# A change to a kernel

A Trainium2 kernel in Tile for eight cores. Each change is traced through the code before it is run; then its result is given, and at the end why.

## The inputs

From the reference program:

~~~python
kernel_name = 'mk_xattn_seq_d1_seqx_r4_64a91f'
~~~

The reference program's inputs, by name, type and shape, before any split over the cores:

~~~text
x: bfloat16 [16, 112, 320]
ctx_2048: bfloat16 [16, 375, 512]
fside_S_0: bfloat16 [112]
L0_xattn_W_q: bfloat16 [320, 320]
L0_xattn_W_k: bfloat16 [512, 320]
L0_xattn_W_v: bfloat16 [512, 320]
L0_xattn_W_k_ip: bfloat16 [512, 320]
L0_xattn_W_v_ip: bfloat16 [512, 320]
L0_xattn_W_out: bfloat16 [320, 320]
L0_xattn_b_out: bfloat16 [320]
~~~

## The kernel

This version passes the check below.

~~~python
from contextlib import ExitStack
from concourse import mybir
from concourse.bass import ds
from concourse.bass_primitives import MemoryType
from concourse.libnrt import (
    PhysicalAddress,
    get_dma_mask_from_physical,
    logical_to_physical_core_id,
)
F32 = mybir.dt.float32
BF = mybir.dt.bfloat16
ACT = mybir.ActivationFunctionType
ALU = mybir.AluOpType
AX = mybir.AxisListType
ET = mybir.EngineType
S, C, E, H, DH, T, NIP = 112, 320, 512, 20, 16, 371, 4
TB = 124
NT = (124, 124, 123)
VW_ = 21
CH = 4
CW = CH * S
CS = (128, 128, 64)
LSC = 2.0 ** 20
ZLO, ZHI = 2.0 ** -12, 2.0 ** 24
HC = C // 2
GROUPS = [list(range(8))]
def input_shard_spec():
    b8 = ("core_a", "core_b", "hbm")
    return {"x": (b8, None, None), "ctx_2048": (b8, None, None)}
def kernel(tc, ins, outs):
    nc = tc.nc
    x, ctx, fside = ins["x"], ins["ctx_2048"], ins["fside_S_0"]
    W = {k: ins["L0_xattn_" + k] for k in ("W_q", "W_k", "W_v", "W_k_ip", "W_v_ip", "W_out", "b_out")}
    out = outs[0]
    PE, V, A, G, SP = nc.tensor, nc.vector, nc.scalar, nc.gpsimd, nc.sync
    with ExitStack() as st:
        sb = st.enter_context(tc.sbuf_pool(name="sb", bufs=1))
        ps_s = st.enter_context(tc.psum_pool(name="ps_s", bufs=2))
        ps_y = st.enter_context(tc.psum_pool(name="ps_y", bufs=4))
        def t(shape, dt, name):
            return sb.tile(shape, dt, name=name)
        def bank(kind, shape, dt=F32):
            return {"s": ps_s, "y": ps_y}[kind].tile(shape, dt, name=kind)
        cx = [t([TB, 3, E], BF, f"cx{b}") for b in range(2)]
        ip_sb = t([8, E], BF, "ip_sb")
        wk = t([128, 4, C], BF, "wk")
        wv = t([128, 4, C + 8], BF, "wv")
        wki = t([128, 4, C], BF, "wki")
        wvi = t([128, 4, C], BF, "wvi")
        wq = t([128, 3, C], BF, "wq")
        wo = t([128, 3, C], BF, "wo")
        x_sb = t([S, 2, C], BF, "x_sb")
        fs_b = t([S, 1], BF, "fs_b")
        fs = t([S, 1], F32, "fs")
        wz = t([128, 512], BF, "wz")
        ident = t([128, 128], BF, "ident")
        m8 = t([128, 8], F32, "m8")
        m2 = t([128, 2], F32, "m2")
        sel = t([128, CH, CH], BF, "sel")
        NPT, NPR = 4, 3
        PT = [t([TB, 3, CW + 16], BF, f"PT{i}") for i in range(NPT)]
        PR = [t([TB, 3, CW + 16], BF, f"PR{i}") for i in range(NPR)]
        kT = [t([128, 3, 3 * TB + 4], BF, f"kT{b}") for b in range(2)]
        qb = [t([128, 3, 2, S], BF, f"qb{b}") for b in range(2)]
        va = [t([TB, 3, H, VW_], BF, f"va{b}") for b in range(2)]
        gat = [t([S, 7, C], BF, f"gat{b}") for b in range(2)]
        cT = [t([128, 4, 3 * TB], BF, f"cT{b}") for b in range(2)]
        U = [[t([TB, 3 * TB], BF, f"U{b}{i}") for i in range(3)] for b in range(2)]
        xT = t([128, 3, 2 * S], BF, "xT")
        qT = t([128, 3, 2 * S], BF, "qT")
        ipn = t([8, E], BF, "ipn")
        sq = t([8, E], F32, "sq")
        n2 = t([8, 1], F32, "n2")
        ipT = t([128, 4, 8], BF, "ipT")
        bdk = t([128, 3, 2, 8, 4], BF, "bdk")
        bdv = t([128, 3, 2, 8, 4], BF, "bdv")
        RW = CH * VW_ + CH
        rs = t([S, 10, RW], F32, "rs")
        w = [t([S, H], F32, f"w{b}") for b in range(2)]
        ez = [t([S, H], F32, f"ez{b}") for b in range(2)]
        rz = [t([S, H], F32, f"rz{b}") for b in range(2)]
        at = [t([S, H, DH], BF, f"at{b}") for b in range(2)]
        aT = [t([128, 3, S], BF, f"aT{b}") for b in range(2)]
        aip = t([S, 2, 80], F32, "aip")
        VWt = [t([97, C], BF, f"VW{b}") for b in range(2)]
        pbT = [t([97, S], BF, f"pbT{b}") for b in range(2)]
        zc = t([S, 10, CH], F32, "zc")
        zi = t([S, 10, CH], BF, "zi")
        zn = t([1, 10 * CH], F32, "zn")
        zs = t([1, 1], F32, "zs")
        ones = t([S, 1], BF, "ones")
        mr = t([S, CH], F32, "mr")
        pf = t([S, CH, T], BF, "pf")
        pts = t([TB, CH, 3, S], BF, "pts")
        kst = t([DH, CH, T + 1], BF, "kst")
        qst = t([DH, CH, S], BF, "qst")
        cxs = t([TB, 2, 3, E], BF, "cxs")
        vas = t([TB, 2, 3, H, VW_], BF, "vas")
        sqs = t([S, E], BF, "sqs")
        nst = t([S, CH], F32, "nst")
        pbx = t([80, S], BF, "pbx")
        nq = t([S, 10, CH], F32, "nq")
        dr = st.enter_context(tc.tile_pool(name="dr", bufs=1, space=MemoryType.DRAM))
        kd = dr.tile([2 * C, T + 1], BF, name="kd")
        qd = dr.tile([2 * C, S], BF, name="qd")
        osb = [t([S, C], BF, f"osb{b}") for b in range(2)]
        oview = out.rearrange("(r b) s c -> b s r c", b=2)
        def w512(w):
            return w[:, :].rearrange("(k p) c -> p k c", p=128)
        R = {}
        held = {}
        def setup():
            cv = [ctx[b, 0:372, :].rearrange("(p j) e -> p j e", j=3) for b in range(2)]
            A.preload_act_table_set("natural_log_exp_and_others")
            SP.dma_start(out=cx[0][:, 0, :], in_=cv[0][:, 0, :])
            SP.dma_start(out=cx[0][:, 1:3, :], in_=cv[0][:, 1:3, :])
            SP.dma_start(out=x_sb[:, 0, :], in_=x[0, :, :])
            SP.dma_start(out=wq[:, 0:2, :], in_=W["W_q"][0:256, :].rearrange("(k p) c -> p k c", p=128))
            SP.dma_start(out=wq[0:64, 2, :], in_=W["W_q"][256:320, :])
            for b in range(2):
                SP.dma_start(out=ip_sb[4 * b:4 * b + 4, :], in_=ctx[b, 371:375, :])
            SP.dma_start(out=wk[:], in_=w512(W["W_k"]))
            SP.dma_start(out=x_sb[:, 1, :], in_=x[1, :, :])
            SP.dma_start(out=wv[:, :, 0:C], in_=w512(W["W_v"]))
            SP.dma_start(out=cx[1][:], in_=cv[1])
            SP.dma_start(out=wki[:], in_=w512(W["W_k_ip"]))
            SP.dma_start(out=wvi[:], in_=w512(W["W_v_ip"]))
            SP.dma_start(out=wo[:, 0:2, :], in_=W["W_out"][0:256, :].rearrange("(k p) c -> p k c", p=128))
            SP.dma_start(out=wo[0:64, 2, :], in_=W["W_out"][256:320, :])
            V.memset(wz[:], 0.0)
            pz = bank("y", [128, 512])
            for _ in range(4):
                PE.matmul(pz[:], lhsT=wz[:, 0:128], rhs=wz[:], start=True, stop=True)
            G.memset(wq[64:128, 2, :].bitcast(F32), 0.0)
            G.memset(xT[64:128, 2, :].bitcast(F32), 0.0)
            G.memset(ident[:], 1.0)
            G.affine_select(out=ident[:], in_=ident[:], pattern=[[-1, 128]], compare_op=ALU.is_equal,
                            fill=0.0, base=0, channel_multiplier=1)
            G.memset(m8[:], DH ** -0.5)
            G.affine_select(out=m8[:], in_=m8[:], pattern=[[-16, 8]], compare_op=ALU.is_ge,
                            fill=0.0, base=0, channel_multiplier=1)
            G.affine_select(out=m8[:], in_=m8[:], pattern=[[16, 8]], compare_op=ALU.is_ge,
                            fill=0.0, base=15, channel_multiplier=-1)
            V.tensor_reduce(out=m2[:], in_=m8[:].rearrange("p (k s) -> p s k", s=2), axis=AX.X, op=ALU.add)
            G.dma_start(out=fs_b[:], in_=fside[:].unsqueeze(1))
            for b in range(2):
                G.memset(VWt[b][64:96, :].bitcast(F32), 0.0)
                G.memset(pbT[b][64:96, :].bitcast(F32), 0.0)
                G.memset(pbT[b][96:97, :], 1.0)
                G.dma_start(out=VWt[b][96:97, :], in_=W["b_out"][:].unsqueeze(0))
            for p_ in PT + PR:
                G.memset(p_[:, :, CW:CW + 16], 0.0)
            for b in range(2):
                G.memset(va[b][:, :, :, 16:17], 1.0)
                G.memset(kT[b][:, :, 3 * TB:], 0.0)
            G.memset(ones[:], 1.0)
            G.memset(sel[:], 0.0)
            G.memset(sel[:].rearrange("p a b -> p (a b)")[:, 0:CH * CH:CH + 1], 1.0)
            held["cc"] = st.enter_context(tc.collective(replica_groups=GROUPS, shared_outs=[g[:] for g in gat], sems=3))
            G.tensor_copy(out=fs[:], in_=fs_b[:])
        def ctr_half(b, pc, half, js=(0, 1, 2)):
            for j in js:
                for k in (2 * half, 2 * half + 1):
                    PE.transpose(pc[half][:, k % 2, j * TB:(j + 1) * TB], cx[b][:, j, 128 * k:128 * (k + 1)], ident[0:TB, 0:TB])
        def cev(b, pc, half, eng):
            (V.tensor_copy if eng is V else A.copy)(out=cT[b][:, 2 * half:2 * half + 2, :], in_=pc[half][:])
        def xtrans(b, kind="y"):
            bs = slice(b * S, (b + 1) * S)
            px = bank(kind, [128, 3, S], BF)
            for k in range(3):
                PE.transpose(px[0:CS[k], k, :], x_sb[:, b, 128 * k:128 * k + CS[k]], ident[0:S, 0:S])
            V.tensor_copy(out=xT[:, 0:2, bs], in_=px[:, 0:2, :])
            V.tensor_copy(out=xT[0:64, 2, bs], in_=px[0:64, 2, :])
        def qproj(b, kind="y"):
            bs = slice(b * S, (b + 1) * S)
            pq = bank(kind, [128, 3, S])
            for i in range(3):
                for k in range(3):
                    PE.matmul(pq[0:CS[i], i, :], lhsT=wq[:, k, 128 * i:128 * i + CS[i]], rhs=xT[:, k, bs],
                              start=k == 0, stop=k == 2)
            A.copy(out=qT[:, 0:2, bs], in_=pq[:, 0:2, :])
            A.copy(out=qT[0:64, 2, bs], in_=pq[0:64, 2, :])
        def qblk(b, eng, i0, i1):
            bs = slice(b * S, (b + 1) * S)
            n, m = CS[i0], i1 - i0
            eng.tensor_tensor(out=qb[b][0:n, i0:i1], in0=qT[0:n, i0:i1, bs].unsqueeze(2).broadcast_to([n, m, 2, S]),
                              in1=m2[0:n, :].unsqueeze(1).unsqueeze(3).broadcast_to([n, m, 2, S]), op=ALU.mult)
        def kproj(b, i, kind="y"):
            pk = bank(kind, [128, 420])[:, 0:3 * TB]
            for k in range(4):
                PE.matmul(pk[0:CS[i]], lhsT=wk[:, k, 128 * i:128 * i + CS[i]], rhs=cT[b][:, k, :], start=k == 0, stop=k == 3)
            A.copy(out=kT[b][0:CS[i], i, 0:3 * TB], in_=pk[0:CS[i]])
        def gram(b, i, kind="y"):
            pg = held["pg", b, i] = bank(kind, [TB, 3 * TB])
            for k in range(4):
                PE.matmul(pg[:, i * TB:], lhsT=cT[b][:, k, i * TB:(i + 1) * TB], rhs=cT[b][:, k, i * TB:], start=k == 0, stop=k == 3)
        def gevac(b, i):
            pg = held["pg", b, i]
            V.tensor_copy(out=U[b][i][:, i * TB:(i + 1) * TB], in_=pg[:, i * TB:(i + 1) * TB])
            if i < 2:
                A.mul(out=U[b][i][:, (i + 1) * TB:], in_=pg[:, (i + 1) * TB:], mul=2.0)
        def gram_(b, i):
            gram(b, i)
            gevac(b, i)
        def vproj(b, j, kind="y"):
            pv = bank(kind, [TB, C + 8])
            for k in range(4):
                PE.matmul(pv[:], lhsT=cT[b][:, k, j * TB:(j + 1) * TB], rhs=wv[:, k, :], start=k == 0, stop=k == 3)
            A.copy(out=va[b][:, j, :, 0:16], in_=pv[:, 0:C].rearrange("p (h d) -> p h d", d=16))
            V.tensor_copy(out=va[b][:, j, :, 17:21], in_=pv[:, C + 4 * b:C + 4 * b + 4].unsqueeze(1).broadcast_to([TB, H, 4]))
        def ip_sq():
            A.activation(out=sq[:], in_=ip_sb[:], func=ACT.Square, accum_out=n2[:])
        def ip_ln():
            V.tensor_scalar(out=n2[:], in0=n2[:], scalar1=1e-24, scalar2=None, op0=ALU.max)
            A.activation(out=n2[:], in_=n2[:], func=ACT.Ln, scale=LSC)
            A.activation(out=n2[:], in_=n2[:], func=ACT.Exp, scale=-0.5)
        def ip_nrm():
            V.tensor_scalar(out=ipn[:], in0=ip_sb[:], scalar1=n2[:], scalar2=0.5 * LSC, op0=ALU.mult, op1=ALU.mult)
        def ip_trans(kind="y"):
            pt = bank(kind, [128, 8, 8], BF)
            for k in range(4):
                PE.transpose(pt[:, k, :], ip_sb[:, 128 * k:128 * (k + 1)], ident[0:8, 0:8])
                PE.transpose(pt[:, 4 + k, :], ipn[:, 128 * k:128 * (k + 1)], ident[0:8, 0:8])
            V.tensor_copy(out=wv[:, :, C:C + 8], in_=pt[:, 4:8, :])
            V.tensor_copy(out=ipT[:], in_=pt[:, 0:4, :])
        def ip_kv(wt, bd, kind="y"):
            pk = bank(kind, [128, 3, 2, 4])
            for i in range(3):
                for k in range(4):
                    PE.matmul(pk[0:CS[i], i], lhsT=wt[:, k, 128 * i:128 * i + CS[i]], rhs=ipT[:, k, :], start=k == 0, stop=k == 3)
            for i in range(3):
                n, nh = CS[i], CS[i] // 16
                V.tensor_tensor(out=bd[0:n, i, :, 0:nh, :], in0=pk[0:n, i].unsqueeze(2).broadcast_to([n, 2, nh, 4]),
                                in1=m8[0:n, 0:nh].unsqueeze(1).unsqueeze(3).broadcast_to([n, 2, nh, 4]), op=ALU.mult)
        def ip_score(b, kind="y"):
            pa = bank(kind, [S, 80])
            for i in range(3):
                n, nh = CS[i], CS[i] // 16
                PE.matmul(pa[:, 32 * i:32 * i + 4 * nh], lhsT=qT[0:n, i, b * S:(b + 1) * S], rhs=bdk[0:n, i, b, 0:nh, :], start=True, stop=True)
            V.tensor_copy(out=aip[:, b, :], in_=pa[:])
        def ip_vw(b, late=False, kind="y"):
            pw = bank(kind, [80, C])
            for i in range(3):
                n, nh = CS[i], CS[i] // 16
                PE.matmul(pw[32 * i:32 * i + 4 * nh, :], lhsT=bdv[0:n, i, b, 0:nh, :], rhs=wo[0:n, i, :], start=True, stop=True)
            held["pw", b] = pw
            if not late:
                ip_vw_out(b)
        def ip_vw_out(b):
            A.mul(out=VWt[b][0:80, :], in_=held["pw", b][:], mul=DH ** 0.5)
        seq = [(b, c) for b in range(2) for c in range(5)]
        def score(ns, js):
            tiles = {n: bank("s", [128, 2, 512]) for n in ns}
            for j in js:
                o = (j - js[0]) * 2 * S
                for n in ns:
                    b, c = seq[n]
                    for p in range(2):
                        r = 64 * (c % 2) + 32 * p
                        PE.matmul(tiles[n][:, p, o:o + 2 * S], lhsT=kT[b][r:r + 32, c // 2, j * TB:j * TB + 128],
                                  rhs=qb[b][r:r + 32, c // 2, :, :], start=True, stop=True)
            for n in ns:
                for j in js:
                    o = (j - js[0]) * 2 * S
                    A.activation(out=PT[n % NPT][0:NT[j], j, 0:CW].rearrange("p (a f) -> p a f", a=2),
                                 in_=tiles[n][0:NT[j], :, o:o + 2 * S], func=ACT.Exp)
        def ymul(n, j, kind="y"):
            b, c = seq[n]
            P_, Q_ = PT[n % NPT], PR[n % NPR]
            y_ = bank(kind, [128, 512])
            for i2 in range(j + 1):
                PE.matmul(y_[0:NT[j], 0:CW], lhsT=U[b][i2][0:NT[i2], j * TB:j * TB + NT[j]],
                          rhs=P_[0:NT[i2], i2, 0:CW], start=i2 == 0, stop=i2 == j)
            V.tensor_tensor(out=Q_[0:NT[j], j, 0:CW], in0=y_[0:NT[j], 0:CW], in1=P_[0:NT[j], j, 0:CW], op=ALU.mult)
        def pv(r, n):
            b, c = seq[n]
            for hh in range(CH):
                for j in range(3):
                    PE.matmul(r[:, hh * VW_:(hh + 1) * VW_], lhsT=PT[n % NPT][0:NT[j], j, hh * S:hh * S + 128],
                              rhs=va[b][0:NT[j], j, CH * c + hh, :], start=j == 0, stop=j == 2)
        def pv_nsq(n, kind="y"):
            b, c = seq[n]
            r = bank(kind, [128, RW])
            pv(r, n)
            if 0 < n < 9:
                nsq(r[:, CH * VW_:], n - 1, (0,))
            m = RW if 0 < n < 9 else CH * VW_
            A.copy(out=rs[:, n, 0:m], in_=r[0:S, 0:m])
        def presum(n):
            Q_ = PR[n % NPR]
            G.tensor_tensor(out=Q_[:, 0, 0:CW], in0=Q_[:, 0, 0:CW], in1=Q_[:, 1, 0:CW], op=ALU.add)
            G.tensor_tensor(out=Q_[0:NT[2], 0, 0:CW], in0=Q_[0:NT[2], 0, 0:CW], in1=Q_[0:NT[2], 2, 0:CW], op=ALU.add)
        def nsq(q, n, js, first=True, last=True):
            for j in js:
                for hh in range(CH):
                    PE.matmul(q, lhsT=PR[n % NPR][0:NT[j], j, hh * S:hh * S + 128], rhs=sel[0:NT[j], hh, :],
                              start=first and j == js[0] and hh == 0, stop=last and j == js[-1] and hh == CH - 1)
        tl = [dict(fu=t([S, H, 4], F32, f"fu{b}"), mx=t([S, H], F32, f"mx{b}"), sm=t([S, H], F32, f"sm{b}"),
                   pb=t([S, H, 4], BF, f"pb{b}")) for b in range(2)]
        def rv(b, c0, c1):
            return rs[:, 5 * b + c0:5 * b + c1, 0:CH * VW_].rearrange("p c (h w) -> p c h w", w=VW_)
        def hv(x_, c0, c1):
            return x_[:, CH * c0:CH * c1].rearrange("p (c h) -> p c h", h=CH)
        def tail_ez(b, c0, c1):
            z = rv(b, c0, c1)[:, :, :, 16]
            V.scalar_tensor_tensor(out=hv(ez[b], c0, c1), in0=z, scalar=1e-24, in1=z, op0=ALU.mult, op1=ALU.mult)
        def tail_rz(b, c0, c1):
            V.reciprocal(out=hv(rz[b], c0, c1), in_=rv(b, c0, c1)[:, :, :, 16])
        def tail_a(b, c0, c1, eng):
            eng.tensor_tensor(out=at[b][:, CH * c0:CH * c1, :].rearrange("p (c h) d -> p c h d", h=CH), in0=rv(b, c0, c1)[:, :, :, 0:16],
                              in1=hv(rz[b], c0, c1).unsqueeze(3).broadcast_to([S, c1 - c0, CH, DH]), op=ALU.mult)
        def tail_w(b, c0, c1, src=None):
            if src is None:
                src = rs[:, 5 * b + c0 + 1:5 * b + c1 + 1, CH * VW_:]
            V.tensor_tensor(out=hv(w[b], c0, c1), in0=src, in1=hv(ez[b], c0, c1), op=ALU.max)
        def tail_ln(b):
            A.activation(out=w[b][:], in_=w[b][:], func=ACT.Ln, scale=LSC)
            A.activation(out=w[b][:], in_=w[b][:], func=ACT.Exp, scale=-0.5)
        def tail_at(b, i0, i1, kind="y"):
            pa = bank(kind, [128, 3, S], BF)
            for i in range(i0, i1):
                PE.transpose(pa[0:CS[i], i, :], at[b][:, 8 * i:8 * i + CS[i] // 16, :], ident[0:S, 0:S])
            if i0 == 0:
                A.copy(out=aT[b][:, 0:2, :], in_=pa[:, 0:2, :])
            if i1 == 3:
                A.copy(out=aT[b][0:64, 2, :], in_=pa[0:64, 2, :])
        def tail_c1(b):
            d = tl[b]
            fu = d["fu"]
            V.tensor_tensor(out=fu[:].rearrange("p (c h) n -> p c h n", h=CH), in0=rv(b, 0, 5)[:, :, :, 17:21],
                            in1=hv(w[b], 0, 5).unsqueeze(3).broadcast_to([S, 5, CH, 4]), op=ALU.mult)
        def tail_c2(b):
            fu = tl[b]["fu"]
            V.tensor_tensor(out=fu[:], in0=fu[:], in1=aip[:, b, :].rearrange("p (h n) -> p h n", n=4), op=ALU.add)
        def tail_c3(b):
            d = tl[b]
            mx = d["mx"]
            V.tensor_reduce(out=mx[:], in_=d["fu"][:], axis=AX.X, op=ALU.max)
        def tail_c4(b):
            d = tl[b]
            fu = d["fu"]
            V.tensor_tensor(out=fu[:], in0=fu[:], in1=d["mx"][:].unsqueeze(2).broadcast_to([S, H, 4]), op=ALU.subtract)
        def tail_ex(b):
            fu = tl[b]["fu"]
            A.activation(out=fu[:], in_=fu[:], func=ACT.Exp)
        def tail_d1(b):
            d = tl[b]
            sm = d["sm"]
            V.tensor_reduce(out=sm[:], in_=d["fu"][:], axis=AX.X, op=ALU.add)
        def tail_d2(b):
            sm = tl[b]["sm"]
            V.reciprocal(out=sm[:], in_=sm[:])
        def tail_d3g(b):
            d = tl[b]
            G.tensor_scalar(out=d["sm"][:], in0=d["sm"][:], scalar1=fs[:], scalar2=None, op0=ALU.mult)
            G.tensor_tensor(out=d["pb"][:], in0=d["fu"][:], in1=d["sm"][:].unsqueeze(2).broadcast_to([S, H, 4]), op=ALU.mult)
        def tail_d3(b):
            d = tl[b]
            pb = d["pb"]
            V.scalar_tensor_tensor(out=pb[:], in0=d["fu"][:], scalar=fs[:], in1=d["sm"][:].unsqueeze(2).broadcast_to([S, H, 4]),
                                   op0=ALU.mult, op1=ALU.mult)
        def tail_pt(b, kind="y", via=None):
            d = tl[b]
            pp = bank(kind, [80, S], BF)
            PE.transpose(pp[:], d["pb"][:], ident[0:S, 0:S])
            if via is not None:
                V.tensor_copy(out=via[:], in_=pp[:])
                G.tensor_copy(out=pbT[b][0:80, :], in_=via[:])
                return
            (V.tensor_copy if b else A.copy)(out=pbT[b][0:80, :], in_=pp[:])
        def tail_o(b, kind="y"):
            tl[b]["po"] = [bank(kind, [S, HC]) for _ in range(2)]
            tail_ox(b)
        def tail_ox(b):
            po = tl[b]["po"]
            for v in range(2):
                PE.matmul(po[v][:], lhsT=ident[0:S, 0:S], rhs=x_sb[:, b, HC * v:HC * v + HC], start=True, stop=False)
        def tail_oa(b, i0, i1):
            for i in range(i0, i1):
                for v in range(2):
                    PE.matmul(tl[b]["po"][v][:], lhsT=aT[b][0:CS[i], i, :], rhs=wo[0:CS[i], i, HC * v:HC * v + HC],
                              start=False, stop=False)
        def tail_e(b):
            d = tl[b]
            po = d["po"]
            for v in range(2):
                PE.matmul(po[v][:], lhsT=pbT[b][:], rhs=VWt[b][:, HC * v:HC * v + HC], start=False, stop=True)
            A.copy(out=osb[b][:, 0:HC], in_=po[0][:])
            (V.tensor_copy if b else A.copy)(out=osb[b][:, HC:C], in_=po[1][:])
        def z_excess(c0, c1):
            z = rs[:, c0:c1, 0:CH * VW_].rearrange("p c (h w) -> p c h w", w=VW_)[:, :, :, 16]
            G.tensor_scalar(out=zc[:, c0:c1], in0=z, scalar1=ZLO, scalar2=ZHI, op0=ALU.max, op1=ALU.min)
            G.tensor_tensor(out=zi[:, c0:c1], in0=zc[:, c0:c1], in1=z, op=ALU.subtract)
        def z_sum():
            pc = bank("y", [1, 10 * CH])
            PE.matmul(pc[:], lhsT=ones[:], rhs=zi[:], start=True, stop=True)
            A.activation(out=zn[:], in_=pc[:], func=ACT.Copy, accum_out=zs[:])
        def z_load():
            return nc.values_load(zs[:].bitcast(mybir.dt.int32), engines=(ET.PE, ET.DVE, ET.Activation, ET.Pool, ET.SP),
                                  skip_runtime_bounds_check_because="only compared, never used as an address")
        def redo():
            for b in range(2):
                for src, dst, c0, c1 in ((kT[b], kd, 0, T + 1), (qT, qd, b * S, (b + 1) * S)):
                    r0 = b * C
                    A.dma_start(out=dst[r0:r0 + 256, :].rearrange("(i p) t -> p i t", p=128), in_=src[:, 0:2, c0:c1])
                    A.dma_start(out=dst[r0 + 256:r0 + C, :], in_=src[0:64, 2, c0:c1])
                V.tensor_copy(out=cxs[:, b], in_=cx[b][:])
                V.tensor_copy(out=vas[:, b], in_=va[b][:])
            with tc.For_i(0, 2) as b:
                with tc.For_i(0, 5) as c:
                    redo_chunk(b, c, b * 5 + c)
            for b in range(2):
                tail_ez(b, 0, 5)
                tail_w(b, 0, 5, nq[:, 5 * b:5 * b + 5, :])
                tail_ln(b)
                tail_rz(b, 0, 5)
                tail_a(b, 0, 5, V)
                for f in (tail_c1, tail_c2, tail_c3, tail_c4, tail_ex):
                    f(b)
            tail_at(0, 0, 3, "s")
            tail_at(1, 0, 3, "s")
            for po in tl[0]["po"]:
                PE.matmul(po[:], lhsT=wz[:, 0:S], rhs=wz[:, 0:HC], start=False, stop=True)
            tail_ox(0)
            tail_oa(0, 0, 3)
            for f in (tail_d1, tail_d2, tail_d3):
                f(0)
            tail_pt(0, "s", via=pbx)
        def redo_chunk(b, c, n):
            A.dma_start(out=kst[:], in_=kd[ds(n * 64, 64), :].rearrange("(h d) t -> d h t", d=DH))
            A.dma_start(out=qst[:], in_=qd[ds(n * 64, 64), :].rearrange("(h d) s -> d h s", d=DH))
            f = bank("s", [128, 2, 512])
            r, p_s = f[0:S, 0, 0:CH * VW_].rearrange("p (h w) -> p h w", w=VW_), f[0:S, 1, 0:T]
            for h in range(CH):
                PE.matmul(p_s, lhsT=qst[:, h, :], rhs=kst[:, h, 0:T], start=True, stop=True)
                V.tensor_reduce(out=mr[:, h:h + 1], in_=p_s, axis=AX.X, op=ALU.max)
                V.tensor_scalar(out=mr[:, h:h + 1], in0=mr[:, h:h + 1], scalar1=-(DH ** -0.5), scalar2=None, op0=ALU.mult)
                A.activation(out=pf[:, h, :], in_=p_s, func=ACT.Exp, bias=mr[:, h:h + 1], scale=DH ** -0.5)
                p_t = bank("s", [TB, 3, S], BF)
                for j in range(3):
                    PE.transpose(p_t[0:NT[j], j, :], pf[:, h, j * TB:j * TB + NT[j]], ident[0:S, 0:S])
                A.copy(out=pts[:, h, 0:2, :], in_=p_t[:, 0:2, :])
                A.copy(out=pts[0:NT[2], h, 2, :], in_=p_t[0:NT[2], 2, :])
                p_c = bank("s", [S, E])
                for j in range(3):
                    PE.matmul(p_c[:], lhsT=pts[0:NT[j], h, j, :], rhs=cxs[0:NT[j], ds(b, 1), j, :], start=j == 0, stop=j == 2)
                A.activation(out=sqs[:], in_=p_c[:], func=ACT.Square, accum_out=nst[:, h:h + 1])
            for h in range(CH):
                for j in range(3):
                    PE.matmul(r[:, h, :], lhsT=pts[0:NT[j], h, j, :], rhs=vas[0:NT[j], ds(b, 1), j, ds(c * CH + h, 1), :],
                              start=j == 0, stop=j == 2)
            V.tensor_copy(out=rs[:, ds(n, 1), 0:CH * VW_], in_=f[0:S, 0:1, 0:CH * VW_])
            V.tensor_copy(out=nq[:, ds(n, 1), :], in_=nst[:].unsqueeze(1))
        def warm(n, w=CW, kind="s"):
            pz = bank(kind, [128, 512])
            for _ in range(n):
                PE.matmul(pz[:, 0:w], lhsT=wz[:, 0:128], rhs=wz[:, 0:w], start=True, stop=True)
        def send(b):
            cc = held["cc"]
            recv = cc.sems[b]
            for arm in tc.SwitchCoreId([ET.Pool, ET.SP]):
                base = arm.logical - arm.logical % 8
                rank = arm.logical % 8
                phys = [logical_to_physical_core_id(base + r, arm.node_id_4, trn_type="TRN2") for r in range(8)]
                assert phys[rank] == arm.pa.phys
                if rank == 0:
                    cc.wait_entry_barrier(synchronizes=[gat[b][:]])
                    n = sum(bin(get_dma_mask_from_physical(phys[r], phys[0])).count("1") for r in range(1, 8))
                    cc.wait_inc(recv, n, acquire=[gat[b][:]])
                    SP.dma_start(out=oview[b][:, 0, :], in_=osb[b][:])
                    SP.dma_start(out=oview[b][:, 1:8, :], in_=gat[b][:])
                else:
                    mask = get_dma_mask_from_physical(phys[rank], phys[0])
                    pa = PhysicalAddress.from_phys(phys[0], node_id=arm.node_id_4)
                    cc.remote_dma(gat[b][:, rank - 1, :], osb[b][:], remote_sem=recv, pid=pa.pnc, routing_id=pa.rid,
                                  dma_engine_mask=mask, local_sem=cc.sems[2])
                    if b == 1:
                        cc.wait_inc(cc.sems[2], 2 * bin(mask).count("1"), acquire_for_writing=[o[:] for o in osb],
                                    block_collective=True)
        with tc.manual_schedule(engines={ET.PE, ET.DVE, ET.Activation, ET.Pool, ET.SP}):
            setup()
            pc0 = [bank("s", [128, 2, 3 * TB], BF) for _ in range(2)]
            ctr_half(0, pc0, 0, (0,))
            ctr_half(0, pc0, 1, (0,))
            ctr_half(0, pc0, 0, (1, 2))
            cev(0, pc0, 0, V)
            ctr_half(0, pc0, 1, (1, 2))
            cev(0, pc0, 1, A)
            ip_sq()
            xtrans(0)
            gram(0, 0)
            qproj(0)
            gevac(0, 0)
            ip_ln()
            qblk(0, V, 0, 2)
            kproj(0, 0)
            ip_nrm()
            gram(0, 1)
            gram(0, 2)
            gevac(0, 1)
            gevac(0, 2)
            xtrans(1)
            score((0, 1), (0, 1))
            ip_trans()
            qblk(0, V, 2, 3)
            qproj(1)
            qblk(1, G, 0, 2)
            qblk(1, G, 2, 3)
            vproj(0, 0)
            vproj(0, 1)
            vproj(0, 2)
            score((0, 1), (2,))
            def f_ct1(half):
                if half == 0:
                    held["pc"] = [bank("y", [128, 2, 3 * TB], BF) for i in range(2)]
                ctr_half(1, held["pc"], half)
                cev(1, held["pc"], half, (V, A)[half])
            fill = {
                (0, 0): lambda: kproj(0, 1),
                (0, 2): lambda: f_ct1(0),
                (0, 3): lambda: f_ct1(1),
                (1, 0): lambda: score((2, 3), (0, 1)),
                (1, 1): lambda: kproj(0, 2),
                (1, 2): lambda: kproj(1, 0),
                (1, 3): lambda: score((2, 3), (2,)),
                (2, 0): lambda: gram_(1, 0),
                (2, 2): lambda: gram_(1, 1),
                (3, 0): lambda: (score((4,), (0, 1)), score((4,), (2,))),
                (3, 1): lambda: gram_(1, 2),
                (3, 2): lambda: vproj(1, 0),
                (4, 0): lambda: score((5, 6), (0, 1)),
                (4, 1): lambda: vproj(1, 1),
                (4, 2): lambda: vproj(1, 2),
                (4, 3): lambda: (score((5, 6), (2,))),
                (5, 0): lambda: kproj(1, 1),
                (5, 1): lambda: (tail_ez(0, 0, 5), tail_rz(0, 0, 5), tail_a(0, 0, 5, G)),
                (5, 2): lambda: ip_kv(wki, bdk),
                (5, 3): lambda: ip_kv(wvi, bdv),
                (6, 0): lambda: (tail_w(0, 0, 5), score((7, 8), (0, 1))),
                (6, 1): lambda: (tail_ln(0), kproj(1, 2)),
                (6, 2): lambda: (tail_c1(0), ip_score(0)),
                (6, 3): lambda: (tail_c2(0), score((7, 8), (2,))),
                (7, 0): lambda: (tail_c3(0), ip_score(1)),
                (7, 1): lambda: tail_c4(0),
                (7, 2): lambda: tail_ex(0),
                (7, 3): lambda: tail_d1(0),
                (8, 0): lambda: (score((9,), (0, 1)), score((9,), (2,)), tail_d2(0)),
                (8, 1): lambda: tail_d3g(0),
                (8, 2): lambda: tail_at(0, 0, 3),
            }
            for n in range(9):
                def slot(k):
                    if (n, k) in fill:
                        fill[n, k]()
                ymul(n, 0)
                slot(0)
                ymul(n, 1)
                slot(1)
                ymul(n, 2)
                slot(2)
                if n < 8:
                    pv_nsq(n)
                if n < 8:
                    presum(n)
                slot(3)
            ymul(9, 0)
            pv_nsq(8, "s")
            z_excess(0, 8)
            tail_rz(1, 0, 4)
            ymul(9, 1)
            tail_a(1, 0, 4, G)
            ymul(9, 2)
            pv_nsq(9, "s")
            z_excess(8, 10)
            tail_pt(0, "s")
            q9 = bank("y", [128, 2, CH])
            nsq(q9[:, 0, :], 8, (0, 1, 2))
            nsq(q9[:, 1, :], 9, (0, 1), last=False)
            tail_ez(1, 0, 5)
            tail_rz(1, 4, 5)
            tail_a(1, 4, 5, G)
            tail_w(1, 0, 3)
            nsq(q9[:, 1, :], 9, (2,), first=False)
            tail_w(1, 3, 5, q9[0:S])
            tail_ln(1)
            ip_vw(0, late=True, kind="s")
            z_sum()
            ip_vw_out(0)
            tail_at(1, 0, 3)
            tail_o(0)
            tail_oa(0, 0, 3)
            tail_c1(1)
            tail_c2(1)
            tail_c3(1)
            tail_c4(1)
            warm(1, 128)
            zv = z_load()
            tail_ex(1)
            with tc.If(zv != 0, preferred_fallthrough_block=True):
                redo()
            tail_e(0)
            send(0)
            ip_vw(1)
            tail_o(1, "s")
            tail_d1(1)
            tail_d2(1)
            tail_d3(1)
            tail_pt(1)
            tail_oa(1, 0, 3)
            tail_e(1)
            send(1)
~~~

## The check

Each version is built for the chip and then run in the instruction-level simulator with its race detector on. The run must end, and the outputs must be finite and agree with the reference within bounds. A version can fail by a data race, a semaphore race, a deadlock, NaN or inf, wrong values, a read of memory that it has not written, or a refusal by the build. The simulator fills memory that was never written with NaN and refuses most reads of bytes that still belong to an earlier tile. Tile gives a tile its slot at its first write; tiles of one tag take their slots in the order in which the code first writes them, while other ready work may be reordered; a deadlock over slots is found when the kernel is built.

## Change 1, to the kernel above

~~~diff
--- before.py
+++ after.py
@@ -176,15 +176,24 @@
             pq = bank(kind, [128, 3, S])
             for i in range(3):
                 for k in range(3):
-                    PE.matmul(pq[0:CS[i], i, :], lhsT=wq[:, k, 128 * i:128 * i + CS[i]], rhs=xT[:, k, bs],
-                              start=k == 0, stop=k == 2)
-            A.copy(out=qT[:, 0:2, bs], in_=pq[:, 0:2, :])
-            A.copy(out=qT[0:64, 2, bs], in_=pq[0:64, 2, :])
+                    lq = wq[:, k, 128 * i:128 * i + CS[i]]
+                    if i == 2:
+                        lq = lq.unsqueeze(1).broadcast_to([128, 2, 64])
+                    PE.matmul(pq[:, i, :], lhsT=lq, rhs=xT[:, k, bs], start=k == 0, stop=k == 2)
+            A.copy(out=qT[:, :, bs], in_=pq[:])
         def qblk(b, eng, i0, i1):
             bs = slice(b * S, (b + 1) * S)
-            n, m = CS[i0], i1 - i0
-            eng.tensor_tensor(out=qb[b][0:n, i0:i1], in0=qT[0:n, i0:i1, bs].unsqueeze(2).broadcast_to([n, m, 2, S]),
-                              in1=m2[0:n, :].unsqueeze(1).unsqueeze(3).broadcast_to([n, m, 2, S]), op=ALU.mult)
+            r, m = (slice(64 * b, 64 * b + 64) if i0 == 2 else slice(0, 128)), i1 - i0
+            n = r.stop - r.start
+            eng.tensor_tensor(out=qb[b][r, i0:i1], in0=qT[r, i0:i1, bs].unsqueeze(2).broadcast_to([n, m, 2, S]),
+                              in1=m2[r, :].unsqueeze(1).unsqueeze(3).broadcast_to([n, m, 2, S]), op=ALU.mult)
+        def kproj2():
+            pk = [bank("y", [128, 420])[:, 0:3 * TB] for _ in range(2)]
+            for k in range(4):
+                for b in range(2):
+                    PE.matmul(pk[b][64 * b:64 * b + 64], lhsT=wk[:, k, 256:C], rhs=cT[b][:, k, :], start=k == 0, stop=k == 3)
+            for b in range(2):
+                A.copy(out=kT[b][64 * b:64 * b + 64, 2, 0:3 * TB], in_=pk[b][64 * b:64 * b + 64])
         def kproj(b, i, kind="y"):
             pk = bank(kind, [128, 420])[:, 0:3 * TB]
             for k in range(4):
@@ -248,7 +257,9 @@
                 ip_vw_out(b)
         def ip_vw_out(b):
             A.mul(out=VWt[b][0:80, :], in_=held["pw", b][:], mul=DH ** 0.5)
-        seq = [(b, c) for b in range(2) for c in range(5)]
+        seq = [(0, c) for c in range(5)] + [(1, c) for c in range(4, -1, -1)]
+        def row0(b, c):
+            return 64 * b if c == 4 else 64 * (c % 2)
         def score(ns, js):
             tiles = {n: bank("s", [128, 2, 512]) for n in ns}
             for j in js:
@@ -256,7 +267,7 @@
                 for n in ns:
                     b, c = seq[n]
                     for p in range(2):
-                        r = 64 * (c % 2) + 32 * p
+                        r = row0(b, c) + 32 * p
                         PE.matmul(tiles[n][:, p, o:o + 2 * S], lhsT=kT[b][r:r + 32, c // 2, j * TB:j * TB + 128],
                                   rhs=qb[b][r:r + 32, c // 2, :, :], start=True, stop=True)
             for n in ns:
@@ -285,7 +296,7 @@
             if 0 < n < 9:
                 nsq(r[:, CH * VW_:], n - 1, (0,))
             m = RW if 0 < n < 9 else CH * VW_
-            A.copy(out=rs[:, n, 0:m], in_=r[0:S, 0:m])
+            A.copy(out=rs[:, 5 * b + c, 0:m], in_=r[0:S, 0:m])
         def presum(n):
             Q_ = PR[n % NPR]
             G.tensor_tensor(out=Q_[:, 0, 0:CW], in0=Q_[:, 0, 0:CW], in1=Q_[:, 1, 0:CW], op=ALU.add)
@@ -311,7 +322,8 @@
                               in1=hv(rz[b], c0, c1).unsqueeze(3).broadcast_to([S, c1 - c0, CH, DH]), op=ALU.mult)
         def tail_w(b, c0, c1, src=None):
             if src is None:
-                src = rs[:, 5 * b + c0 + 1:5 * b + c1 + 1, CH * VW_:]
+                o = 5 * b + (-1 if b else 1)
+                src = rs[:, o + c0:o + c1, CH * VW_:]
             V.tensor_tensor(out=hv(w[b], c0, c1), in0=src, in1=hv(ez[b], c0, c1), op=ALU.max)
         def tail_ln(b):
             A.activation(out=w[b][:], in_=w[b][:], func=ACT.Ln, scale=LSC)
@@ -400,10 +412,10 @@
                                   skip_runtime_bounds_check_because="only compared, never used as an address")
         def redo():
             for b in range(2):
-                for src, dst, c0, c1 in ((kT[b], kd, 0, T + 1), (qT, qd, b * S, (b + 1) * S)):
+                for src, dst, c0, c1, t0 in ((kT[b], kd, 0, T + 1, 64 * b), (qT, qd, b * S, (b + 1) * S, 0)):
                     r0 = b * C
                     A.dma_start(out=dst[r0:r0 + 256, :].rearrange("(i p) t -> p i t", p=128), in_=src[:, 0:2, c0:c1])
-                    A.dma_start(out=dst[r0 + 256:r0 + C, :], in_=src[0:64, 2, c0:c1])
+                    A.dma_start(out=dst[r0 + 256:r0 + C, :], in_=src[t0:t0 + 64, 2, c0:c1])
                 V.tensor_copy(out=cxs[:, b], in_=cx[b][:])
                 V.tensor_copy(out=vas[:, b], in_=va[b][:])
             with tc.For_i(0, 2) as b:
@@ -520,31 +532,30 @@
                 (0, 2): lambda: f_ct1(0),
                 (0, 3): lambda: f_ct1(1),
                 (1, 0): lambda: score((2, 3), (0, 1)),
-                (1, 1): lambda: kproj(0, 2),
-                (1, 2): lambda: kproj(1, 0),
+                (1, 1): lambda: kproj2(),
                 (1, 3): lambda: score((2, 3), (2,)),
                 (2, 0): lambda: gram_(1, 0),
+                (2, 1): lambda: kproj(1, 1),
                 (2, 2): lambda: gram_(1, 1),
-                (3, 0): lambda: (score((4,), (0, 1)), score((4,), (2,))),
+                (3, 0): lambda: score((4, 5), (0, 1)),
                 (3, 1): lambda: gram_(1, 2),
                 (3, 2): lambda: vproj(1, 0),
-                (4, 0): lambda: score((5, 6), (0, 1)),
+                (3, 3): lambda: score((4, 5), (2,)),
                 (4, 1): lambda: vproj(1, 1),
                 (4, 2): lambda: vproj(1, 2),
-                (4, 3): lambda: (score((5, 6), (2,))),
-                (5, 0): lambda: kproj(1, 1),
-                (5, 1): lambda: (tail_ez(0, 0, 5), tail_rz(0, 0, 5), tail_a(0, 0, 5, G)),
+                (5, 0): lambda: score((6, 7), (0, 1)),
+                (5, 1): lambda: (tail_ez(0, 0, 5), tail_rz(0, 0, 5), tail_a(0, 0, 5, G), kproj(1, 0)),
                 (5, 2): lambda: ip_kv(wki, bdk),
-                (5, 3): lambda: ip_kv(wvi, bdv),
-                (6, 0): lambda: (tail_w(0, 0, 5), score((7, 8), (0, 1))),
-                (6, 1): lambda: (tail_ln(0), kproj(1, 2)),
+                (5, 3): lambda: (score((6, 7), (2,)), ip_kv(wvi, bdv)),
+                (6, 0): lambda: (tail_w(0, 0, 4), tail_w(0, 4, 5, rs[:, 9:10, CH * VW_:])),
+                (6, 1): lambda: tail_ln(0),
                 (6, 2): lambda: (tail_c1(0), ip_score(0)),
-                (6, 3): lambda: (tail_c2(0), score((7, 8), (2,))),
+                (6, 3): lambda: (tail_c2(0), score((8, 9), (0, 1))),
+                (7, 3): lambda: (tail_d1(0), score((8, 9), (2,))),
                 (7, 0): lambda: (tail_c3(0), ip_score(1)),
                 (7, 1): lambda: tail_c4(0),
                 (7, 2): lambda: tail_ex(0),
-                (7, 3): lambda: tail_d1(0),
-                (8, 0): lambda: (score((9,), (0, 1)), score((9,), (2,)), tail_d2(0)),
+                (8, 0): lambda: tail_d2(0),
                 (8, 1): lambda: tail_d3g(0),
                 (8, 2): lambda: tail_at(0, 0, 3),
             }
@@ -565,23 +576,24 @@
                 slot(3)
             ymul(9, 0)
             pv_nsq(8, "s")
-            z_excess(0, 8)
-            tail_rz(1, 0, 4)
+            z_excess(0, 6)
+            z_excess(7, 10)
+            tail_rz(1, 1, 5)
             ymul(9, 1)
-            tail_a(1, 0, 4, G)
+            tail_a(1, 1, 5, G)
             ymul(9, 2)
             pv_nsq(9, "s")
-            z_excess(8, 10)
+            z_excess(5, 7)
             tail_pt(0, "s")
             q9 = bank("y", [128, 2, CH])
-            nsq(q9[:, 0, :], 8, (0, 1, 2))
-            nsq(q9[:, 1, :], 9, (0, 1), last=False)
+            nsq(q9[:, 1, :], 8, (0, 1, 2))
+            nsq(q9[:, 0, :], 9, (0, 1), last=False)
             tail_ez(1, 0, 5)
-            tail_rz(1, 4, 5)
-            tail_a(1, 4, 5, G)
-            tail_w(1, 0, 3)
-            nsq(q9[:, 1, :], 9, (2,), first=False)
-            tail_w(1, 3, 5, q9[0:S])
+            tail_rz(1, 0, 1)
+            tail_a(1, 0, 1, G)
+            tail_w(1, 2, 5)
+            nsq(q9[:, 0, :], 9, (2,), first=False)
+            tail_w(1, 0, 2, q9[0:S])
             tail_ln(1)
             ip_vw(0, late=True, kind="s")
             z_sum()
~~~

### Trace

1. The hunks in order.
 - `qproj`: block 2 now uses a repeated `lq` of [128, 2, 64]. It writes all 128 rows of `pq`, then makes one full copy into `qT`.
 - `qblk`: block 2 uses rows 64b to 64b+63.
 - `kproj2`: new, with two "y" banks, writing `kT[b][64b:64b+64, 2]`.
 - `seq` reverses batch 1, and `row0` gives the score rows.
 - `pv_nsq` writes `rs` row 5b+c instead of n.
 - `tail_w` takes its source offset as +1 or -1.
 - `redo` takes row offset `t0`.
 - The fill table moves kproj, score and tail_w calls.
 - The end block changes the `z_excess`, `tail_rz`, `tail_a`, `q9` and `tail_w` ranges.

2. `qproj`. `lq.unsqueeze(1).broadcast_to([128, 2, 64])` gives 128 stationary columns, matching `pq[:, i, :]` with 128 partitions. Its later dims are free-dim steps, one of them 0. The Trainium skill (SBUF) requires only that dim 0 step one row, and the passing `lhsT=bdv[0:n, i, b, 0:nh, :]` already has several free dims. The contraction now uses the same 128 rows as before. For k=2, rows 64 to 127 of `wq` and `xT` are zeroed in `setup`. All 3*112 columns of all 128 rows of `pq` are written before the copy. Size is 1344 bytes, one bank. `qT` block 2 then holds the same heads in rows 0-63 and 64-127.

3. `qblk`. For b=1, i0=2, r is 64:128 and n is 64. `m2[p, s]` is nonzero where (p//16)%2 equals s, with period 32, so rows 64 to 127 repeat rows 0 to 63. The inputs and the output all start at partition 64. For i0=0 the range is all 128 rows. `qb[1][64:128, 2]` is therefore the masked block 2 of batch 1.

4. `kproj2`. `pk[1][64:128]` has M=64 from column tile 64, and `wk[:, k, 256:C]` is 64 columns. The two open groups interleave over k but sit in two different "y" tiles, so the `start` of one cannot clear the bits of the other. Each tile is 1680 bytes, one bank. It needs `cT[1]`, written by `f_ct1` at (0,2) and (0,3), before (1,1). At (1,1) the held "pc" tiles are already evacuated, so at most the two `pk` tiles and the tail of one `y_` are live among four slots. No slot cycle follows. Columns 372 to 375 of `kT` come from `G.memset(kT[b][:, :, 3 * TB:], 0.0)` on all rows.

5. Do the scores read written rows? n=4 is (0,4), rows 0 and 32. n=5 is (1,4), rows 64 and 96. Both read block 2, filled at (1,1), and are scored at (3,0). n=6,7 are (1,3),(1,2), block 1, from `kproj(1, 1)` at (2,1) and scored at (5,0). n=8,9 are (1,1),(1,0), block 0, from `kproj(1, 0)` at (5,1) and scored at (6,3). Each n and p has its own bank, and one bank sees one row tile within a score call, so the row-tile collision in the Trainium skill (PSUM) does not arise.

6. Are the `PT` buffers free? Score 4,5 at (3,0) overwrites PT[0] and PT[1], last read in n=0 and n=1. Score 6,7 at (5,0) overwrites PT[2] and PT[3], last read in n=2 and 3. Score 8,9 at (6,3) overwrites PT[0] and PT[1], last read by `pv_nsq(4)` and `pv_nsq(5)`. The j=2 parts come at (3,3), (5,3) and (7,3), before `ymul(4, 2)`, `ymul(6, 2)` and `ymul(8, 2)`. Each score call takes both "s" slots and frees them with its exps.

7. The norm columns of `rs`. Trip n stores the norms of n-1 in its own row. n=1 to 4 put chunks (0,0) to (0,3) in rows 1 to 4. n=5 puts (0,4) in row 9. n=6 puts (1,4) in row 8, n=7 puts (1,3) in row 7, n=8 puts (1,2) in row 6. `tail_w(0, 0, 4)` reads rows 1:5, and its companion reads row 9, written in n=5 before (6,0). `tail_w(1, 2, 5)` has o=4 and reads rows 6:9. For chunks (1,1) and (1,0), q9[:,1] takes n=8 and q9[:,0] takes n=9, and `tail_w(1, 0, 2, q9[0:S])` matches. In q9 the n=8 group is complete before the n=9 `start` clears bits but not data. The (2,) continuation adds on columns 0-3, whose bits are set. These all close.

8. The value columns of `rs` at the end. After the loop, n=0 to 7 have written rows 0,1,2,3,4,9,8,7. `pv_nsq(8, "s")` writes row 5+1=6. Row 5 belongs to n=9, (1,0). Then comes `z_excess(0, 6)`. Is row 5 written by then? `z_excess` reads `z = rs[:, c0:c1, 0:CH * VW_]...[:, :, :, 16]`, so (0, 6) covers rows 0,1,2,3,4,5. Row 5 is written only by `A.copy(out=rs[:, 5 * b + c, 0:m], ...)` of `pv_nsq(9, "s")`, which stands after `tail_rz`, `ymul(9, 1)`, `tail_a` and `ymul(9, 2)`. Nothing in `setup` memsets `rs`. The write inside `redo` comes later still. Program order therefore puts this read before the first write of row 5, and no schedule can make the bytes valid: Tile would order the later write after the read. In the old version (0, 8) covered exactly rows written by n=0 to 7, and the row of n=9 was left to `z_excess(8, 10)`.

9. What the early read produces. The four elements per partition of row 5 are fill NaN. `G.tensor_scalar(out=zc..., ...max ... min)` reads them, and the following subtract reads `z` again, so `zi` row 5 would be NaN for a time if these reads were let through. `z_excess(5, 7)` later recomputes row 5, and computes row 6, from good data before `z_sum`. The final outputs would thus be finite and right. The fault is the read itself: memory never written.

10. The neighbours. `z_excess(7, 10)` reads rows 7 to 9, all written. `tail_rz(1, 1, 5)` and `tail_a(1, 1, 5, G)` read rows 6 to 9, all written. `tail_ez(1, 0, 5)` and `tail_rz(1, 0, 1)` come after `pv_nsq(9)`. In `redo`, kT rows start at t0=64b and qT rows 0-63 of block 2 are valid for both batches. `redo_chunk` indexes `rs` by b*5+c, matching the new layout.

11. Weighing. The reordering is consistent everywhere except in `z_excess(0, 6)`, whose upper bound takes in row 5, one chunk before its producer. The read is certain on every run, and nothing before it fails. The forecast is a failure on the read of unwritten `rs` row 5. Because the fill is NaN, the same event could be reported as NaN on the way. A pass remains only if neither is checked at that instruction, since the values are later replaced.

Verdict before the run: it reads memory that it has not written, or goes out of bounds (chance of passing: 8 in 100).

### Result

The version was refused by the build.

~~~text
AssertionError: matmul: the stationary operand (lhsT) lowers to [[960, 128], [0, 2], [1, 64]], which must be a [K, M] pattern with exactly one free dimension (got 3 dims including the partition dim); slice or rearrange lhsT so its free dims merge (the compiler back end: "RHS AP can only have one free dimension")
~~~

## Trying a fix

The message refuses a matmul whose `lhsT` lowers to `[[960, 128], [0, 2], [1, 64]]`. The 960 is the row of `wq`, 3 * 320 elements; 128 is its partitions; `[0, 2]` comes from `broadcast_to([128, 2, 64])` and `[1, 64]` from the 64 columns of block 2. Steps 0 and 1 cannot merge into one free dimension, unlike the contiguous `bdv[0:n, i, b, 0:nh, :]` that step 2 compared. The change's `lq` in `qproj` set this off. With the one full copy into `qT` kept, a repair must still fill both halves of `pq` block 2. Two complete three-matmul groups with the plain 64-column slice, at output partitions 0 and 64, do so without another copy of the weights. No other printed `lhsT` is a broadcast. The separate early read of `rs` row 5, found in step 8, is mended too: only row 5 waits for `pv_nsq(9, "s")`.

~~~diff
--- before.py
+++ after.py
@@ -176,9 +176,8 @@
             pq = bank(kind, [128, 3, S])
             for i in range(3):
-                for k in range(3):
-                    lq = wq[:, k, 128 * i:128 * i + CS[i]]
-                    if i == 2:
-                        lq = lq.unsqueeze(1).broadcast_to([128, 2, 64])
-                    PE.matmul(pq[:, i, :], lhsT=lq, rhs=xT[:, k, bs], start=k == 0, stop=k == 2)
+                for r in ((0, 64) if i == 2 else (0,)):
+                    for k in range(3):
+                        PE.matmul(pq[r:r + CS[i], i, :], lhsT=wq[:, k, 128 * i:128 * i + CS[i]], rhs=xT[:, k, bs],
+                                  start=k == 0, stop=k == 2)
             A.copy(out=qT[:, :, bs], in_=pq[:])
         def qblk(b, eng, i0, i1):
@@ -577,6 +576,6 @@
             ymul(9, 0)
             pv_nsq(8, "s")
-            z_excess(0, 6)
-            z_excess(7, 10)
+            z_excess(0, 5)
+            z_excess(6, 10)
             tail_rz(1, 1, 5)
             ymul(9, 1)
@@ -584,5 +583,5 @@
             ymul(9, 2)
             pv_nsq(9, "s")
-            z_excess(5, 7)
+            z_excess(5, 6)
             tail_pt(0, "s")
             q9 = bank("y", [128, 2, CH])
~~~

Each stationary operand in `qproj` now has one free dimension of 128 or 64 elements. The two block 2 groups lie in different quadrants and each finishes before the next starts, so no partial sum loses its bits, and all 128 rows are written before the copy. `z_excess` now covers rows 0 to 4 and 6 to 9 early, and row 5 after its producer. The remaining risk is a fault in the reordered scores or slots that the refusal hid; none shows in the recount. Chance of passing: 85 in 100.

The patched version passed the check.

The run confirms that the patch cures the refusal and that the reordered kernel passes; it was not run on a chip. The broadcast matmuls give way to two plain groups, three more matmuls per `qproj` call, and rows 64 to 127 of block 2 are still filled for batch 0, where `qblk` reads only rows 0 to 63. `wq` with block 2 stored twice would also do. The `z_excess` hunks were not tested alone.

## Why change 1 failed

The rule is in the build's message, which quotes the compiler back end for it: the free dims of a stationary operand must merge into one. Here the two free dims would merge only if the outer step equalled the inner step times the inner count, 64, and the broadcast gives 0. Before the change `qproj` passed the plain slice of `wq`.

The second fault has its own rule: an elementwise read of an SBUF tile, such as `G.tensor_scalar` and `G.tensor_tensor` in `z_excess`, must come after the first write of its bytes. Before the change the row of n=9 lay outside the early `z_excess` range.

On a chip. The build refuses this version, so no program exists and nothing reaches a chip.

The trace in hindsight. Step 2 went wrong. It accepted the operand because later dims are free-dim steps and because "the passing `lhsT=bdv[0:n, i, b, 0:nh, :]` already has several free dims". The steps of that slice were never computed. `bdv` is [128, 3, 2, 8, 4], so its free dims are [4, nh] and [1, 4]; 4 × 1 = 4, and they merge into one run. No passing stationary operand has a zero step, while `broadcast_to` appears only in elementwise operands. Writing out the steps would have separated the cases. The SBUF page's rule on dim 0 is a separate rule from the one on the count of free dims.

Steps 8 and 9 describe a real second fault by program order. The patched version removes that read too, but no run showed its failure, because the build stopped first. Step 11 ranked it first although a build refusal precedes every simulation, and its "nothing before it fails" is false.

To carry over. When a change gives a matmul a new stationary operand, write its [step, count] pairs and check that the free dims merge into one; a zero-step broadcast before [1, 64] never does. An existing multi-dim `lhsT` is a precedent only after its own steps have been shown to merge.
